# A change to a kernel

A Trainium2 kernel in raw Bass. Each change is traced through the code before it is run; then its result is given, and at the end why.

## The inputs

The reference program's inputs, by name, type and shape:

~~~text
x: float32 [6250, 128]
src: int32 [106250]
dst: int32 [106250]
edge_attr_64: float32 [106250, 64]
edge_weight: float32 [106250]
L0_gnn_W1: float32 [128, 192]
L0_gnn_b1: float32 [128]
L0_gnn_W2: float32 [128, 128]
L0_gnn_b2: float32 [128]
L0_gnn_Wih: float32 [384, 128]
L0_gnn_bih: float32 [384]
L0_gnn_Whh: float32 [384, 128]
L0_gnn_bhh: float32 [384]
L1_gnn_W: float32 [128, 128]
L1_gnn_bias: float32 [128]
L2_gnn_W: float32 [128, 128]
L2_gnn_b: float32 [128]
L2_gnn_prelu_w: float32 [1]
L3_gnn_W1: float32 [128, 256]
L3_gnn_b1: float32 [256]
L3_gnn_W2: float32 [256, 256]
L3_gnn_b2: float32 [256]
L3_gnn_W3: float32 [256, 128]
L3_gnn_b3: float32 [128]
~~~

## The kernel

This version passes the check below. Parts that the changes do not touch are left out, as marked.

~~~python
from contextlib import ExitStack
import concourse.bass as bass
from concourse import mybir
P = 128
N = 6250
E = 106250
FD = 128
ED = 64
HID = 256
NB = (N + P - 1) // P
NP = NB * P
TS = 16
# ... lines 13 to 15 left out
TH = 4
W = 64
HS = T // TH
RING = 8
PAD_NODE = N
CB = 7
CHUNKS = NB // CB
EPS = 1e-5
VT = 20
NK = (NB + 1) // 2
NV = 5
SUBS = -(-NK // 2)
HALF = 7
STAGES = 3
GB = 4
# ... lines 31 to 35 left out
PER_GROUP = 17
EARLY_BY, LATE_BY = 1, 18
# ... lines 38 to 73 left out
def build(nc, a, out):
    with ExitStack() as ctx:
        def sb(name, shape, dt=F32, c=ctx):
            return c.enter_context(nc.sbuf_tensor(name, shape, dt))
        def ps(name, shape, c):
            return c.enter_context(nc.psum_tensor(name, shape, F32))
# ... lines 80 to 89 left out
        tables = [nc.dram_tensor(f"x_table{i}", [NP, 3 * FD], BF16).ap() for i in range(2)]
        tables += [nc.dram_tensor("x_table2", [NP, FD], F32).ap()]
        h_table = nc.dram_tensor("h_table", [NP, HID], F32).ap()
        m_table = nc.dram_tensor("m_table", [NP, FD], F32).ap()
# ... lines 94 to 119 left out
        l3w2 = sb("l3w2", [P, 2, HID])
# ... lines 121 to 126 left out
        rows_a = sb("rows_a", [P, 3 * NP // 2])
# ... lines 128 to 149 left out
        def planes_of(rows):
            return rows[:, 0:3 * NP // 2].bitcast(BF16).rearrange("p (b q f) -> p q b f", q=3, b=NB)
        def triples_of(rows):
            return rows[:, 0:3 * NP // 2].bitcast(BF16).rearrange("p (b c) -> p b c", b=NB)
        with ExitStack() as c:
# ... lines 155 to 176 left out
            with nc.Block() as block:
                @block.sync
                def _(sp):
# ... lines 180 to 186 left out
                    for to, name in loads:
                        sp.dma_start(to[:], a[name]).then_inc(weights_in, 16)
# ... lines 189 to 242 left out
                def _(pe):
# ... lines 244 to 249 left out
                    mm.then_inc(rep_done, 1)
# ... lines 251 to 256 left out
        with ExitStack() as c:
# ... lines 258 to 262 left out
            with nc.Block() as block:
                @block.sync
                def _(sp):
# ... lines 266 to 272 left out
                    sp.wait_ge(left_zero, 16 * (2 * NP // (2 * P)))
                @block.tensor
                def _(pe):
                    pe.wait_ge(xt_in, 16)
                    for q, (j, n) in enumerate(PG):
# ... lines 278 to 282 left out
                        mm.then_inc(p_mul, 1)
# ... lines 284 to 290 left out
        with ExitStack() as c:
# ... lines 292 to 322 left out
            hot = sb("hot", [P, 4, TH, W], F32, c)
# ... lines 324 to 336 left out
            pa = ps("pa", [P, 512], c)
# ... lines 338 to 344 left out
            hot_ready, step_sum, added = sem("hot_ready"), sem("step_sum"), sem("added")
# ... lines 346 to 349 left out
            NARROW = LOWS[0]
# ... lines 351 to 379 left out
            with nc.Block() as block:
                @block.vector
                def _(dve):
# ... lines 383 to 474 left out
                    def message_sum(j):
                        if j >= 4:
                            dve.wait_ge(step_sum, j // 2 - 1)
                        V.tensor_tensor(hot[:, j % 4], per_block(iota_row[:, 0:W], TH),
                                        per_row(local0[:, j * TH:(j + 1) * TH], W), ALU.is_equal).then_inc(hot_ready, 1)
                        dve.wait_ge(gathered[j % RING], 16 * TH * (j // RING + 1))
                        dve.wait_ge(edge_mul, j + 1)
                        V.tensor_tensor(msg[:, j % 4], pm[:, j % 2], ring[:, j % RING], ALU.add).then_inc(pre_done, 1)
                    def add_sums(i):
                        ats = [dve.value_load(first_i[0:1, 2 * i + h:2 * i + h + 1], min_val=0, max_val=NP) for h in range(2)]
                        if i:
                            dve.wait_ge(added, i)
                        dve.wait_ge(step_sum, i + 1)
                        to = [acc[:, bass.ds(at, W)] for at in ats]
                        chain.step(V.tensor_tensor(to[0], to[0], pa[:, 0:W], ALU.add))
                        V.tensor_tensor(to[1], to[1], pa[:, W:2 * W], ALU.add).then_inc(added, 1)
# ... lines 491 to 519 left out
                    dve.wait_ge(added, HS // 2)
# ... lines 521 to 580 left out
                def _(pe):
                    def ranks(u):
# ... lines 583 to 585 left out
                        at = ps_sort[:, 0:VT * NK].rearrange("p (t k) -> p t k", k=NK)
                        nc.tensor.matmul(at, tri_b[:], in_pair[:, :, 0:NK], start=True, stop=False)
                        for t in range(VT - 1):
                            mm = nc.tensor.matmul(at[:, t + 1:VT, :], ones_b[:],
                                                  in_pair[:, t:t + 1, 0:NK].to_broadcast([P, VT - 1 - t, NK]),
                                                  start=False, stop=(t == VT - 2))
                        mm.then_inc(ranked, 1)
                    def sort(u):
                        pe.wait_ge(lots_ready, 2 * u + 2)
                        for t in range(VT):
                            mm = nc.tensor.matmul(ps_sort[:, 0:NV * (NK + 1)], at_rank[:, :, t],
                                                  spread[:, t].rearrange("p v k -> p (v k)"),
                                                  start=(t == 0), stop=(t == VT - 1))
                        mm.then_inc(sorted_, 1)
                    def blocks(n):
# ... lines 601 to 608 left out
                        for j, k in enumerate(sub_pairs(s)):
# ... lines 610 to 614 left out
                            rows = hot_d[:, h, j0 + j, :]
# ... lines 616 to 624 left out
                            mm = nc.tensor.matmul(ps_deg[:, 64 + 4 * u:68 + 4 * u], rows, slots[:, u % 2, 2:NV + 1, k],
                                                  start=False, stop=False)
                            if u >= NARROW:
                                mm.then_inc(filled, 1)
                        if u < NARROW:
                            mm.then_inc(filled, 1)
# ... lines 631 to 634 left out
                        for j, k in enumerate(sub_pairs(s)):
                            for q in range(2):
                                if 2 * k + q < NB:
                                    half = hot_s[:, h, j0 + j, q * P:(q + 1) * P]
                                    for v in range(3):
                                        mm = nc.tensor.matmul(ps_mat[:, f % 3, (2 * j + q) * P:(2 * j + q + 1) * P], half,
                                                              hot_w[:, h, v, j0 + j, :], start=(v == 0), stop=(v == 2))
                        mm.then_inc(filled, 1)
                    def edge_part(j):
# ... lines 644 to 647 left out
                        for t in range(TH):
                            mm = nc.tensor.matmul(pm[:, j % 2, t * FD:(t + 1) * FD],
                                                  edge[:, i % 2, (h * TH + t) * P:(h * TH + t + 1) * P], w1eT[:],
                                                  start=True, stop=True)
                        mm.then_inc(edge_mul, 1)
                    def sum_part(i):
                        pe.wait_ge(msg_done, 2 * i + 2)
                        pe.wait_ge(hot_ready, 2 * i + 2)
                        if i:
                            pe.wait_ge(added, i)
                        for h in range(2):
                            j = 2 * i + h
                            for t in range(TH):
                                mm = nc.tensor.matmul(pa[:, h * W:(h + 1) * W], msg[:, j % 4, t * FD:(t + 1) * FD],
                                                      hot[:, j % 4, t, :], start=(t == 0), stop=(t == TH - 1))
                        mm.then_inc(step_sum, 1)
# ... lines 664 to 690 left out
                def _(act):
                    for n in range(UN):
                        (u, s), q = divmod(n, SUBS), n % STAGES
                        w = sub_cols(s)
                        if n >= STAGES:
                            act.wait_ge(staged_out[q], 16 * sum(stores(i) for i in range(q, n, STAGES)))
# ... lines 697 to 706 left out
                        to = st_cnt[:, q, 1, 0:w] if u < NARROW else st_wt[:, q, 0:w]
                        nc.scalar.copy(to, ps_mat[:, f % 3, 0:w]).then_inc(evicted, 1)
# ... lines 709 to 714 left out
                def _(pool):
# ... lines 716 to 724 left out
                def _(sp):
# ... lines 726 to 743 left out
                    for q in range(STAGES):
                        sp.wait_ge(staged_out[q], 16 * sum(stores(i) for i in range(q, UN, STAGES)))
# ... lines 746 to 749 left out
            with ExitStack() as c2:
                rec_t = sb("rec_t", [P, 8], F32, c2)
                near = sb("near", [P, 3], F32, c2)
# ... lines 753 to 770 left out
                with nc.Block() as block:
                    @block.sync
                    def _(sp):
# ... lines 774 to 780 left out
                    def _(pool):
# ... lines 782 to 791 left out
                    def _(pe):
# ... lines 793 to 797 left out
                        def a_tile(v, t):
# ... lines 799 to 805 left out
                            nc.tensor.matmul(pa[:, 0:P], row1[:], hot2[:, 1, :], start=False, stop=False).then_inc(rest_used, 1)
# ... lines 807 to 812 left out
                    def _(act):
# ... lines 814 to 816 left out
                    def _(dve):
# ... lines 818 to 820 left out
                        def a_tile(v, t):
                            taken_by(dve, rest_in, 16)
                            dve.sem_inc(rest_go, 1)
                            V.tensor_tensor(near[:], rec_t[:, 2:5], iota_blk[:, bass.ds(v, 1)].to_broadcast([P, 3]),
                                            ALU.subtract).then_inc(rest_near, 1)
# ... lines 826 to 834 left out
                        def at_end(v):
# ... lines 836 to 838 left out
                            to = acc[:, bass.ds(v * P, P)]
                            V.tensor_tensor(to, to, pa[:, 0:P], ALU.add).then_inc(rest_near, 1)
# ... lines 841 to 866 left out
        with ExitStack() as c:
# ... lines 868 to 871 left out
            small = sb("small_gru", [P, 4, CB], F32, c)
# ... lines 873 to 880 left out
            with nc.Block() as block:
                @block.tensor
                def _(pe):
                    for n in range(NB):
# ... lines 885 to 892 left out
                        for cols, terms in (
# ... lines 894 to 896 left out
                            for q, (node_part, wt) in enumerate(terms):
                                mm = nc.tensor.matmul(o[:, cols], node_part, wt, start=(q == 0),
                                                      stop=(q == len(terms) - 1))
                        mm.then_inc(conv_done, 1)
                @block.scalar
                def _(act):
                    for ch in range(CHUNKS):
                        at = 4 * ch
                        act.wait_ge(act_in, at + 1)
                        nc.scalar.activation(t1[:, :, 0:2 * FD], t1[:, :, 0:2 * FD], ACT.Sigmoid).then_inc(act_out, 1)
                        act.wait_ge(act_in, at + 2)
                        nc.scalar.activation(t1[:, :, 2 * FD:3 * FD], t1[:, :, 2 * FD:3 * FD], ACT.Tanh).then_inc(act_out, 1)
                        act.wait_ge(act_in, at + 3)
                        nc.scalar.activation(t1[:, :, 0:FD], y2[:, ch % 2], ACT.Square).then_inc(act_out, 1)
                        act.wait_ge(act_in, at + 4)
                        nc.scalar.activation(small[:, 2, :], small[:, 1, :], ACT.Sqrt).then_inc(act_out, 1)
                @block.sync
                def _(sp):
# ... lines 915 to 917 left out
                    for ch in range(CHUNKS + 2):
# ... lines 919 to 923 left out
                        if ch >= 2:
                            js = slice((ch - 2) * CB, (ch - 1) * CB)
# ... lines 926 to 933 left out
                def _(dve):
# ... lines 935 to 940 left out
                    for ch in range(CHUNKS):
                        js = slice(ch * CB, (ch + 1) * CB)
                        xc = x[:, js, :]
                        y = y2[:, ch % 2]
                        at = 4 * ch
# ... lines 946 to 958 left out
                        dve.wait_ge(act_out, at + 1)
                        chain.step(V.tensor_tensor(h_n, h_n, gate_r, ALU.mult))
                        V.tensor_tensor(i_n, i_n, h_n, ALU.add).then_inc(act_in, 1)
                        dve.wait_ge(act_out, at + 2)
# ... lines 963 to 969 left out
                        V.tensor_tensor(y, y, per_row(s_sum, FD), ALU.subtract).then_inc(act_in, 1)
                        dve.wait_ge(act_out, at + 3)
                        chain.step(V.tensor_reduce(s_var, t1[:, :, 0:FD], AX.X, ALU.add))
                        V.tensor_scalar(s_var, s_var, 1.0 / FD, EPS, ALU.mult, ALU.add).then_inc(act_in, 1)
                        dve.wait_ge(act_out, at + 4)
# ... lines 975 to 979 left out
                        chain.step(V.tensor_tensor(rest, y, planes[:, 0, js, :], ALU.subtract))
                        chain.step(V.tensor_copy(planes[:, 1, js, :], rest))
                        chain.step(V.tensor_tensor(rest, rest, planes[:, 1, js, :], ALU.subtract))
                        V.tensor_copy(planes[:, 2, js, :], rest).then_inc(rows_ready, 1)
                        dve.wait_ge(rows_ready, ch + 1)
        clear_sems()
        edge_ctx.close()
        rows_b = sb("rows_b", [P, 2 * NP])
# ... lines 988 to 994 stand in the diff
            stats = [given] if exact else [given[:, q] for q in range(3)]
            MDT = F32 if exact else BF16
            two = kind == "hidden2"
            wide = K * P
            RDT, row_n = (F32, wide) if exact else (BF16, 3 * P)
            low_n, low_js, low_loc, low_at = LOWS[lows], low_steps[lows], low_local[lows], low_first[lows]
            low_groups = list(range(low_n // GB))
            products = [GROUPS - 1] + list(range(low_n // GB, GROUPS - 1))
            dense = len(products)
            if both:
                each = dense / (len(low_groups) + 1)
                mixed = []
# ... lines 1007 to 1010 left out
            has_fwd = [g * GB >= low_n for g in products]
# ... lines 1012 to 1014 left out
            beside = [[] for _ in weights]
            so_far = 0
            for n, w in enumerate(weights):
                so_far += w
                done = sum(len(js) for js in beside)
                beside[n] = [j for j in range(done, min(low_js, so_far * low_js // usable))]
            assert sum(len(js) for js in beside) == low_js
            span = LAP if lows == 1 else low_n * P
            begun = [((p + 1) * CHKS + FIRST, g) for p, g in enumerate(products)]
            fwd_before = [sum(has_fwd[:p]) * CHKS + (ch if has_fwd[p] else 0) for p in range(len(products)) for ch in range(CHKS)]
            fwd_chunks = [n for n in range(len(products) * CHKS) if has_fwd[n // CHKS]]
            if both:
                for n, g in begun:
                    assert g * GB >= low_n or sum(len(js) for js in beside[:n]) >= min(low_js, PER_GROUP * g + LATE_BY)
            if not both:
                free = [p * CHKS + at for p in range(1, len(products) + 1) for at in LATER]
                for q in low_groups:
                    at = next(n for n in free if sum(len(js) for js in beside[:n]) >= min(low_js, PER_GROUP * q + LATE_BY))
                    free = [n for n in free if n > at]
                    begun.append((at, q))
            begun.sort()
            tasks, starts = [g for _, g in begun], [n for n, _ in begun]
            TASKS = len(tasks)
            ENDS = starts[-1] + 5
            if lows == 1:
                for g, n in zip(tasks, starts):
# ... lines 1041 to 1049 stand in the diff
                rev = sb(f"rev_{name}", [P, REVS, CHK, GB * P], BF16, c) if both else None
                once = 1 if exact else 2
                sums = sb(f"sums_{name}", [P, once, K, GB * P], F32, c)
                lefts = 1 if two else 2
                left = sb(f"left_{name}", [P, lefts, K, GB * P], F32, c)
                diag = sb(f"diag_{name}", [P, 2, GB, P], F32, c)
                own = None if exact else sb(f"own_{name}", [P, 2, GB, P], F32, c)
                ys = 1 if kind in ("hidden", "hidden2") else 2
                y2 = sb(f"y_{name}", [P, ys, GB, Fo], F32, c)
                t1 = None if kind in ("hidden", "hidden2") else sb(f"t1_{name}", [P, GB, Fo], F32, c)
# ... lines 1060 to 1071 stand in the diff
                sums_room = sums_room[:, wide:]
                if not exact:
                    sums_room = sums_room.bitcast(BF16)
                hot2 = sums_room[:, 0:kinds * P].rearrange("p (q c) -> p q c", q=kinds)
                row2 = sums_room[:, kinds * P:kinds * (P + row_n)].rearrange("p (q c) -> p q c", q=kinds)
                po = ps(f"po_{name}", [P, 2, K, 512], c)
                pcs = 1 if exact and kind != "last" else 2
# ... lines 1079 to 1085 stand in the diff
                self_ready, taken = sem(f"self_ready_{name}"), sem(f"taken_{name}")
                left_in = [sem(f"left_in_{name}{q}") for q in range(2)]
                conv_done, conv_read = sem(f"conv_done_{name}"), sem(f"conv_read_{name}")
# ... lines 1089 to 1093 left out
                gathered = [sem(f"gathered_{name}{q}") for q in range(RL)]
                hot_ready, step_sum, added = sem(f"hot_ready_{name}"), sem(f"step_sum_{name}"), sem(f"added_{name}")
# ... lines 1096 to 1103 left out
                mid_ready, planes_ready = sem(f"mid_ready_{name}"), sem(f"planes_ready_{name}")
                near_at = 4 if both else 5 + lows
                EARLY = 2 if exact else CHKS + 1
                assert exact or sum(len(js) for js in beside[:EARLY - 1]) <= RL
                def blocks_in(g):
                    return min(GB, NB - g * GB)
                def nodes_of(g):
# ... lines 1111 to 1116 stand in the diff
                    return rounds, tiles
                def at_task(n):
                    return [(f, n - at) for f, at in enumerate(starts) if 0 <= n - at < 5]
                def steps_at(n):
                    return beside[n] if n < len(beside) else []
                with nc.Block() as block:
                    @block.sync
                    def _(sp):
# ... lines 1125 to 1146 left out
                    def _(pool):
                        def rest():
                            rounds, tiles = rest_counts(pool)
                            def a_round(v):
                                def a_tile(t):
                                    taken_by(pool, rest_go, 1)
                                    pool.sem_inc(passed, 1)
                                    for q in range(kinds):
                                        at = kinds - 1 - q
                                        pool.indirect_dma_start(
                                            row2[:, q, :], None, table,
                                            bass.IndirectOffsetOnAxis(rec_t[:, at:at + 1].bitcast(U32), 0)
# ... lines 1159 to 1162 left out
                            reg_loop(pool, rounds, a_round)
                        def rows_of_step(j):
                            if j >= RL:
# ... lines 1166 to 1172 stand in the diff
                        for j in range(ahead):
                            rows_of_step(j)
                        rest()
                        for j in range(ahead, low_js):
                            rows_of_step(j)
                    @block.tensor
                    def _(pe):
                        free_at_first(pe, rest_used)
                        def rest():
                            rounds, tiles = rest_counts(pe)
                            def a_round(v):
                                def a_tile(t):
                                    taken_by(pe, rest_got, 1)
                                    taken_by(pe, rest_hot, kinds)
                                    for q in range(kinds):
                                        for k in range(row_n // P):
                                            o = k if exact else 0
                                            mm = nc.tensor.matmul(pl[:, o * P:(o + 1) * P], row2[:, q, k * P:(k + 1) * P],
                                                                  hot2[:, q, :], start=False, stop=False)
                                    mm.then_inc(rest_used, 1)
# ... lines 1193 to 1195 left out
                                nc.tensor.matmul(pl[:, 0:wide], zero[:, 0:P], zero[:, 0:wide], start=False,
# ... lines 1197 to 1199 left out
                        def half_step(j):
                            pe.wait_ge(hot_ready, j + 1)
                            if exact:
# ... lines 1203 to 1215 stand in the diff
                            p, ch = divmod(n, CHKS)
                            g = products[p]
                            steps = steps_at(n)
# ... lines 1219 to 1227 left out
                            if ch == 0 and p >= 2:
                                pe.wait_ge(taken, sum(at < n for at in starts))
                            for j in range(CHK):
# ... lines 1231 to 1235 left out
                                for k in range(K):
                                    for q, rows in enumerate(stats):
                                        mm = nc.tensor.matmul(
# ... lines 1239 to 1241 left out
                                if j == CHK - 1:
                                    mm.then_inc(chunk_used, 1)
# ... lines 1244 to 1246 left out
                        def own_part(f, b, alone):
# ... lines 1248 to 1252 left out
                            for k in range(K):
                                for d in range(nb):
                                    rows = given[:, g * GB + d, k * P:(k + 1) * P] if exact else own[:, f % 2, d, :]
                                    mm = nc.tensor.matmul(po[:, b, k, d * P:(d + 1) * P], rows, diag[:, f % 2, d, :],
                                                          start=alone, stop=(alone or d == nb - 1))
                            mm.then_inc(summed, 1)
                        def conv(f):
# ... lines 1260 to 1264 left out
                            for d in range(blocks_in(tasks[f])):
                                o = pc[:, f % pcs, d * Fo:(d + 1) * Fo]
                                if kind == "last":
                                    mm = nc.tensor.transpose(o, sums[:, f % once, 0, d * P:(d + 1) * P], ident[:])
                                else:
                                    for k in range(K):
                                        mm = nc.tensor.matmul(o, sums[:, f % once, k, d * P:(d + 1) * P], wts[k],
                                                              start=(k == 0), stop=(k == K - 1))
                            mm.then_inc(conv_done, 1)
                        def turn(f):
                            pe.wait_ge(y_ready, f + 1)
                            for k in range(2):
                                for d in range(blocks_in(tasks[f])):
                                    mm = nc.tensor.transpose(pc[:, 0, (k * GB + d) * P:(k * GB + d + 1) * P],
                                                             y2[:, f % ys, d, k * P:(k + 1) * P], ident[:])
                            mm.then_inc(turned, 1)
                        def widths(f):
# ... lines 1282 to 1284 left out
                            for d in range(blocks_in(tasks[f])):
                                for k in range(2):
                                    mm = nc.tensor.matmul(pw[:, d * P:(d + 1) * P], y_t[:, k, d * P:(d + 1) * P],
                                                          l3w3[:, k, :], start=(k == 0), stop=(k == 1))
                            mm.then_inc(wide_done, 1)
# ... lines 1290 to 1308 left out
                    def _(act):
                        rounds, tiles = rest_counts(act)
                        free_at_first(act, rest_free)
                        def a_round(v):
# ... lines 1313 to 1318 left out
                            act.dma_start(left_sum[:, 0:K, bass.ds(v * P, P)], rest_s).then_inc(rest_out, 16)
# ... lines 1320 to 1322 left out
                        def load_left(f):
                            g = tasks[f]
                            nb = blocks_in(g)
                            if f >= lefts:
                                act.wait_ge(taken, f - lefts + 1)
                            act.dma_start(left[:, f % lefts, :, 0:nb * P], left_sum[:, 0:K, g * GB * P:(g * GB + nb) * P]
# ... lines 1329 to 1343 stand in the diff
                            act.wait_ge(rows_ready, f + 1)
                            if kind == "last":
                                if nb * P + g * GB * P <= N:
                                    act.dma_start(out[g * GB * P:(g * GB + nb) * P, :].rearrange("(b p) f -> p b f", p=P),
                                                  x[:, js, :]).then_inc(rows_out[f % 2], 16)
                                else:
                                    act.dma_start(out[g * GB * P:N, :], x[0:N - g * GB * P, g * GB, :]
# ... lines 1351 to 1359 left out
                        for n in range(ENDS):
# ... lines 1361 to 1365 left out
                            for f, piece in at_task(n):
# ... lines 1367 to 1379 left out
                                if kind in ("relu", "prelu", "last") and piece == 3:
                                    act.wait_ge(act_in, 2 * f + 2)
                                    nc.scalar.activation(small[:, 2, 0:nb], small[:, 1, 0:nb], ACT.Sqrt).then_inc(act_out, 1)
                                if piece == 4:
                                    store(f)
                        act.wait_ge(rows_out[0], 16 * ((TASKS + 1) // 2))
                        act.wait_ge(rows_out[1], 16 * (TASKS // 2))
                    @block.vector
# ... lines 1388 to 1393 stand in the diff
                            def a_round(v):
                                def a_tile(t):
                                    taken_by(dve, rest_in, 16)
                                    dve.sem_inc(rest_go, 1)
                                    V.tensor_tensor(near[:, 0:kinds], rec_t[:, near_at:near_at + kinds],
                                                    iota_blk[:, bass.ds(v, 1)].to_broadcast([P, kinds]),
                                                    ALU.subtract).then_inc(rest_near, 1)
# ... lines 1401 to 1408 left out
                                V.tensor_copy(rest_s, pl[:, 0:wide].rearrange("p (k c) -> p k c", c=P)).then_inc(rest_near, 1)
# ... lines 1410 to 1413 left out
                        def low_hots(j):
                            ts = slice(j * TH, (j + 1) * TH)
                            if j >= HL:
                                dve.wait_ge(step_sum, j - HL + 1)
                            V.tensor_tensor(hot[:, j % HL], per_block(iota_row[:, 0:W], TH), per_row(low_loc[:, ts], W),
                                            ALU.is_equal).then_inc(hot_ready, 1)
# ... lines 1420 to 1440 stand in the diff
                            if f >= 2:
                                dve.wait_ge(summed, f - 1)
                            mark = V.tensor_tensor(diag[:, f % 2, 0:nb, :], per_block(ident[:], nb),
                                                   per_row(self_n[:, js], P), ALU.mult)
                            if not exact:
                                mark = V.tensor_tensor(own[:, f % 2, 0:nb, :], x[:, js, :], per_row(dis_in[:, js], FD), ALU.mult)
                            mark.then_inc(self_ready, 1)
                        def add_rev(n):
# ... lines 1449 to 1452 left out
                            to = mat[:, m % slots, 0:nb]
                            V.tensor_tensor(to, to, rev[:, n % REVS, :, 0:nb * P].rearrange("p s (d c) -> p d s c", c=P),
                                            ALU.add).then_inc(chunk_ready, 1)
# ... lines 1456 to 1461 stand in the diff
                            mark = V.tensor_tensor(s, po[:, b, :, 0:nb * P], left[:, f % lefts, :, 0:nb * P], ALU.add)
                            if is_low(g):
                                chain.step(mark)
                                dve.wait_ge(added, min(low_js, PER_GROUP * g + LATE_BY))
                                at = g * GB * P % span
                                mark = V.tensor_tensor(s, s, acc[:, :, at:at + nb * P], ALU.add)
# ... lines 1468 to 1474 stand in the diff
                                    end += W
                                chain.step(V.memset(acc[:, :, at:end], 0.0))
                        def finish(f):
                            nb, js = blocks_in(tasks[f]), nodes_of(tasks[f])
                            xc = x[:, js, :]
# ... lines 1480 to 1483 left out
                            V.tensor_tensor(y, pc[:, f % pcs, 0:nb * Fo].rearrange("p (b f) -> p b f", f=Fo),
                                            per_row(dis_in[:, js], Fo), ALU.mult).then_inc(conv_read, 1)
                            dve.wait_ge(conv_read, f + 1)
                            chain.step(V.tensor_tensor(y, y, per_block(bias, nb), ALU.add))
                            if kind == "hidden":
                                chain.step(V.tensor_scalar(y, y, 0.0, None, ALU.max))
                                V.tensor_tensor(made[:, js, :], y, per_row(dis_out[:, js], Fo), ALU.mult).then_inc(rows_ready, 1)
# ... lines 1491 to 1504 left out
                            V.tensor_tensor(y, y, per_row(s_sum, FD), ALU.subtract).then_inc(act_in, 1)
                        def finish_norm(f):
                            nb, js = blocks_in(tasks[f]), nodes_of(tasks[f])
# ... lines 1508 to 1519 left out
                            if kind == "prelu":
                                V.tensor_tensor(made[:, js, :], xc, per_row(dis_out[:, js], FD), ALU.mult).then_inc(rows_ready, 1)
# ... lines 1522 to 1525 left out
                            chain.step(V.tensor_copy(made[:, 1, js, :], t))
                            chain.step(V.tensor_tensor(t, t, made[:, 1, js, :], ALU.subtract))
                            V.tensor_copy(made[:, 2, js, :], t).then_inc(rows_ready, 1)
                            dve.wait_ge(rows_ready, f + 1)
                        def finish_wide(f):
                            nb, js = blocks_in(tasks[f]), nodes_of(tasks[f])
                            dve.wait_ge(wide_done, f + 1)
# ... lines 1533 to 1539 stand in the diff
                            add_rev(1)
                        own_rows(0)
                        for n in range(ENDS):
                            if n == EARLY - 1:
                                rest()
                                if exact:
# ... lines 1546 to 1550 left out
                                    take(f, (p - 1) % 2)
                                    if f + 1 < TASKS:
                                        own_rows(f + 1)
# ... lines 1554 to 1564 stand in the diff
                                if piece == FINISH:
                                    finish(f)
                                if two and piece == 2:
                                    finish_wide(f)
# ... lines 1569 to 1587 stand in the diff
    from concourse.bass_utils import run_bass_kernel_spmd
    i = {k: np.asarray(v) for k, v in inputs.items()}
    def padded(v, n, fill):
# ... lines 1591 to 1632 left out
~~~

## The check

Each version is built for the chip and then run in the instruction-level simulator with its race detector on. The run must end, and the outputs must be finite and agree with the reference within bounds. A version can fail by a data race, a semaphore race, a deadlock, NaN or inf, wrong values, a read of memory that it has not written, or a refusal by the build. The simulator fills memory that was never written with NaN and refuses most reads of bytes that still belong to an earlier tile. The race detector takes semaphore waits and drains, with what follows from them, as order. Queue order serves between TensorE's matmuls and transposes, except in the row-tile case below; on another engine it does not order a compute instruction's write after an earlier compute instruction's read, whatever the distance. It also counts as data races, when nothing orders them, two engines on one PSUM bank and 32-partition quadrant, reads included; two matmuls from different row tiles of one tiling mode into one bank and quadrant; and two Pool instructions in which different Q7 cores both read or both write the same 16 partitions, the cores being counted from each operand's start partition. A wait on an engine's compute instruction covers its earlier compute instructions. Most reads of SBUF or PSUM bytes last written under another tensor's name are refused, padding included.

## Change 1, to the kernel above

~~~diff
--- before.py
+++ after.py
@@ -988,7 +988,7 @@
         def rows_of(rows, width):
             return rows[:, 0:NB * width].rearrange("p (b f) -> p b f", f=width)
         def layer(name, kind, K, Fo, given, mats, self_n, dis_in, bias, dis_out, wts, table, table_out, made, stored, slots,
-                  lows, spare):
+                  lows, ring_rooms, split_rooms):
             both = len(mats) == 2
             exact = kind not in ("relu", "prelu")
             weighted = exact
@@ -1041,9 +1041,10 @@
                     if g * GB < low_n:
                         assert sum(len(js) for js in beside[:n]) < PER_GROUP * (g + LAP // (GB * P)) - EARLY_BY
             FINISH = 1 if kind in ("hidden", "hidden2") else 2
-            RL = 3 if two else 4
-            HL = 2 if two else 4
-            pas = 1 if two else 3
+            RL = len(ring_rooms)
+            HL, HOTS_AHEAD = (3, 1) if two else (8, 3)
+            SPLITS = 2 if two else 2 + len(split_rooms)
+            PAS, LAG = (4, 2) if two else (9, 3)
             with ExitStack() as c:
                 mat = sb(f"mat_{name}", [P, slots, GB, CHK, P], MDT, c)
                 REVS = 3
@@ -1060,12 +1061,12 @@
                 small = sb(f"small_{name}", [P, 4, GB], F32, c)
                 y_t = sb(f"yt_{name}", [P, 2, GB * P], F32, c) if two else None
                 acc = sb(f"acc_{name}", [P, K, span + W], F32, c)
-                room = spare[:, 0:RL * TH * wide] if exact else spare[:, 0:RL * TH * row_n // 2].bitcast(BF16)
-                ring = room.rearrange("p (q t f) -> p q t f", q=RL, t=TH)
+                ring = [(room if exact else room.bitcast(BF16)).rearrange("p (t f) -> p t f", t=TH) for room in ring_rooms]
                 hot = sb(f"hot_{name}", [P, HL, TH, W], BF16, c)
-                split = sb(f"split_{name}", [P, 2, 3, TH, wide], BF16, c) if exact else None
+                split = [sb(f"split{q}_{name}", [P, 3, TH, wide], BF16, c)[:] for q in range(2)] if exact else []
+                split += [room.bitcast(BF16).rearrange("p (v t f) -> p v t f", v=3, t=TH) for room in split_rooms]
                 rec_t = sb(f"rec_{name}", [P, 8], F32, c)
-                near = sb(f"near_{name}", [P, 2], F32, c)
+                near = small[:, 0, 0:2]
                 kinds = 2 if both else 1
                 sums_room = sums[:].rearrange("p q k c -> p (q k c)")
                 rest_s = sums_room[:, 0:wide].rearrange("p (k c) -> p k c", c=P)
@@ -1079,7 +1080,8 @@
                 pc = ps(f"pc_{name}", [P, pcs, Fo * GB], c)
                 pw = ps(f"pw_{name}", [P, 512], c) if two else None
                 pl = ps(f"pl_{name}", [P, 512], c)
-                pa = pl[:].unsqueeze(1) if two else ps(f"pa_{name}", [P, pas, 512], c)
+                pa = pl[:].unsqueeze(1) if two else ps(f"pa_{name}", [P, 3, 512], c)
+                banks = 1 if two else 3
                 mat_in = [sem(f"mat_in_{name}{q}") for q in range(slots)]
                 rev_in = [sem(f"rev_in_{name}{q}") for q in range(REVS)]
                 summed, chunk_ready, chunk_used = sem(f"summed_{name}"), sem(f"chunk_ready_{name}"), sem(f"chunk_used_{name}")
@@ -1111,6 +1113,9 @@
                     return slice(g * GB, g * GB + blocks_in(g))
                 def is_low(g):
                     return g * GB < low_n
+                def sum_room(j):
+                    r = j % PAS
+                    return pa[:, r % banks, (r // banks) * K * W:(r // banks + 1) * K * W]
                 def rest_counts(eng):
                     rounds = eng.value_load(left_i[0:1, 0:1], min_val=1, max_val=NB)
                     tiles = eng.value_load(left_i[0:1, 2:3], min_val=1, max_val=T)
@@ -1166,7 +1171,7 @@
                                 wait_apart(pool, planes_ready if exact else step_sum, j - RL + 1, passed)
                             for t in range(TH):
                                 pool.indirect_dma_start(
-                                    ring[:, j % RL, t, :], None, table,
+                                    ring[j % RL][:, t, :], None, table,
                                     bass.IndirectOffsetOnAxis(low_src[:, j * TH + t:j * TH + t + 1].bitcast(U32), 0)
                                 ).then_inc(gathered[j % RL], 16)
                         ahead = 0 if exact else RL
@@ -1203,13 +1208,14 @@
                                 pe.wait_ge(planes_ready, j + 1)
                             else:
                                 pe.wait_ge(gathered[j % RL], 16 * TH * (j // RL + 1))
-                            if j >= pas:
-                                pe.wait_ge(added, j - pas + 1)
+                            if j >= PAS:
+                                pe.wait_ge(added, j - PAS + 1)
+                            to = sum_room(j)
                             for k in range(K):
                                 for t in range(TH):
                                     for v in range(3):
-                                        rows = split[:, j % 2, v, t, k * P:(k + 1) * P] if exact else ring[:, j % RL, t, v * P:(v + 1) * P]
-                                        mm = nc.tensor.matmul(pa[:, j % pas, k * W:(k + 1) * W], rows, hot[:, j % HL, t, :],
+                                        rows = split[j % SPLITS][:, v, t, k * P:(k + 1) * P] if exact else ring[j % RL][:, t, v * P:(v + 1) * P]
+                                        mm = nc.tensor.matmul(to[:, k * W:(k + 1) * W], rows, hot[:, j % HL, t, :],
                                                               start=(t == 0 and v == 0), stop=(t == TH - 1 and v == 2))
                             mm.then_inc(step_sum, 1)
                         def chunk(n):
@@ -1329,15 +1335,15 @@
                                           ).then_inc(left_in[f % 2], 16)
                         def high(j):
                             act.wait_ge(gathered[j % RL], 16 * TH * (j // RL + 1))
-                            if j >= 2:
-                                act.wait_ge(step_sum, j - 1)
+                            if j >= SPLITS:
+                                act.wait_ge(step_sum, j - SPLITS + 1)
                             for t in range(TH):
-                                part = nc.scalar.activation(split[:, j % 2, 0, t, :], ring[:, j % RL, t, :], ACT.Copy,
+                                part = nc.scalar.activation(split[j % SPLITS][:, 0, t, :], ring[j % RL][:, t, :], ACT.Copy,
                                                             scale=low_weight[:, j * TH + t:j * TH + t + 1])
                             part.then_inc(high_ready, 1)
                         def mid(j):
                             act.wait_ge(high_off, j + 1)
-                            nc.scalar.copy(split[:, j % 2, 1], ring[:, j % RL]).then_inc(mid_ready, 1)
+                            nc.scalar.copy(split[j % SPLITS][:, 1], ring[j % RL]).then_inc(mid_ready, 1)
                         def store(f):
                             g = tasks[f]
                             nb, js = blocks_in(g), nodes_of(g)
@@ -1388,6 +1394,7 @@
                     def _(dve):
                         chain = Chain(dve, d_dve)
                         V = nc.vector
+                        begun_adds = [0]
                         def rest():
                             rounds, tiles = rest_counts(dve)
                             free_at_first(dve, rest_read)
@@ -1420,21 +1427,25 @@
                         def off_high(j):
                             dve.wait_ge(high_ready, j + 1)
                             for t in range(TH):
-                                row = ring[:, j % RL, t, :]
+                                row = ring[j % RL][:, t, :]
                                 part = V.scalar_tensor_tensor(out=row, in0=row, scalar=low_weight[:, j * TH + t:j * TH + t + 1],
-                                                              in1=split[:, j % 2, 0, t, :], op0=ALU.mult, op1=ALU.subtract)
+                                                              in1=split[j % SPLITS][:, 0, t, :], op0=ALU.mult, op1=ALU.subtract)
                             part.then_inc(high_off, 1)
                         def last_plane(j):
                             dve.wait_ge(mid_ready, j + 1)
-                            V.tensor_tensor(split[:, j % 2, 2], ring[:, j % RL], split[:, j % 2, 1],
+                            V.tensor_tensor(split[j % SPLITS][:, 2], ring[j % RL], split[j % SPLITS][:, 1],
                                             ALU.subtract).then_inc(planes_ready, 1)
+                        def add_until(end):
+                            while begun_adds[0] < end:
+                                add_sums(begun_adds[0])
+                                begun_adds[0] += 1
                         def add_sums(j):
                             at = dve.value_load(low_at[0:1, j:j + 1], min_val=0, max_val=span)
                             if j:
                                 dve.wait_ge(added, j)
                             dve.wait_ge(step_sum, j + 1)
                             to = acc[:, :, bass.ds(at, W)]
-                            V.tensor_tensor(to, to, pa[:, j % pas, 0:K * W].rearrange("p (k c) -> p k c", c=W),
+                            V.tensor_tensor(to, to, sum_room(j).rearrange("p (k c) -> p k c", c=W),
                                             ALU.add).then_inc(added, 1)
                         def own_rows(f):
                             nb, js = blocks_in(tasks[f]), nodes_of(tasks[f])
@@ -1456,6 +1467,8 @@
                         def take(f, b):
                             g = tasks[f]
                             nb = blocks_in(g)
+                            if is_low(g):
+                                add_until(min(low_js, PER_GROUP * g + LATE_BY))
                             dve.wait_ge(summed, f + 1)
                             dve.wait_ge(left_in[f % 2], 16 * (f // 2 + 1))
                             s = sums[:, f % once, :, 0:nb * P]
@@ -1468,7 +1481,7 @@
                             mark.then_inc(taken, 1)
                             if is_low(g) and lows == 1 and (g + 1) * GB < low_n:
                                 dve.wait_ge(taken, f + 1)
-                                dve.wait_ge(added, sum(len(js) for js in beside[:starts[f]]))
+                                dve.wait_ge(added, begun_adds[0])
                                 end = at + nb * P
                                 if end == span:
                                     chain.step(V.tensor_tensor(acc[:, :, 0:W], acc[:, :, 0:W], acc[:, :, span:], ALU.add))
@@ -1533,7 +1546,7 @@
                             V.tensor_tensor(made[:, js, :], pw[:, 0:nb * P].rearrange("p (b f) -> p b f", f=FD),
                                             per_row(dis_out[:, js], FD), ALU.mult).then_inc(rows_ready, 1)
                         chain.step(V.memset(acc[:], 0.0))
-                        for j in range(HL - 1):
+                        for j in range(HOTS_AHEAD):
                             low_hots(j)
                         if both:
                             add_rev(0)
@@ -1554,11 +1567,11 @@
                             if both and n + 2 in fwd_chunks:
                                 add_rev(n + 2)
                             for j in steps_at(n):
-                                if j + HL - 1 < low_js:
-                                    low_hots(j + HL - 1)
+                                if j + HOTS_AHEAD < low_js:
+                                    low_hots(j + HOTS_AHEAD)
                                 if exact and j + 1 < low_js:
                                     off_high(j + 1)
-                                add_sums(j)
+                                add_until(j + 1 - LAG)
                                 if exact and j + 1 < low_js:
                                     last_plane(j + 1)
                             for f, piece in at_task(n):
@@ -1569,19 +1582,23 @@
                                 if piece == 3 and kind in ("relu", "prelu", "last"):
                                     finish_norm(f)
             clear_sems()
-        def spare_of(rows, used):
-            return rows[:, used:used + 3 * NP // 2 - NP]
-        spare_a, spare_b = spare_of(rows_a, NP), spare_of(rows_b, 3 * NP // 2)
+        def rooms_of(rows, at, end, size):
+            return [rows[:, q:q + size] for q in range(at, end - size + 1, size)]
+        step_planes, step_rows = TH * 3 * P // 2, TH * P
+        a_end, b_end = 3 * NP // 2, 2 * NP
         layer("l1", "relu", 1, FD, planes_of(rows_a), (counts_fwd, counts_rev), self1, dis1, l1b, dis2, [l1w[:]],
-              tables[0], tables[1], planes_of(rows_b), triples_of(rows_b), 3, 0, spare_b)
+              tables[0], tables[1], planes_of(rows_b), triples_of(rows_b), 3, 0, rooms_of(rows_b, a_end, b_end, step_planes), [])
         layer("l2", "prelu", 1, FD, planes_of(rows_b), (counts_fwd,), self2, dis2, l2b, dis3, [l2w[:]],
-              tables[1], tables[2], rows_of(rows_a, FD), rows_of(rows_a, FD), 3, 0, spare_b)
+              tables[1], tables[2], rows_of(rows_a, FD), rows_of(rows_a, FD), 6, 0,
+              rooms_of(rows_b, a_end, b_end, step_planes) + rooms_of(rows_a, NP, a_end, step_planes), [])
         layer("l3a", "hidden", 1, HID, rows_of(rows_a, FD), (weights_fwd,), self3, dis3, l3b1, dis3, [l3w1[:]],
-              tables[2], h_table, rows_of(rows_b, HID), rows_of(rows_b, HID), 3, 0, spare_a)
+              tables[2], h_table, rows_of(rows_b, HID), rows_of(rows_b, HID), 3, 0, rooms_of(rows_a, NP, a_end, step_rows), [])
         layer("l3b", "hidden2", 2, HID, rows_of(rows_b, HID), (weights_fwd,), self3, dis3, l3b2, dis3,
-              [l3w2[:, 0, :], l3w2[:, 1, :]], h_table, m_table, rows_of(rows_a, FD), rows_of(rows_a, FD), 2, 1, spare_a)
+              [l3w2[:, 0, :], l3w2[:, 1, :]], h_table, m_table, rows_of(rows_a, FD), rows_of(rows_a, FD), 2, 1,
+              rooms_of(rows_a, NP, a_end, 2 * step_rows), [])
         layer("l3c", "last", 1, FD, rows_of(rows_a, FD), (weights_fwd,), self3, dis3, l3b3, None, None,
-              m_table, None, None, None, 3, 0, spare_a)
+              m_table, None, None, None, 3, 0, rooms_of(rows_a, NP, a_end, step_rows),
+              rooms_of(rows_b, 0, 3 * step_planes, step_planes))
 def kernel(**inputs):
     import numpy as np
     import concourse.bacc as bacc
~~~

### Trace

1. Hunks in order.
- Signature: `spare` becomes `ring_rooms, split_rooms`.
- `RL = len(ring_rooms)`; `HL, HOTS_AHEAD` = (3,1) or (8,3); `SPLITS`; `PAS, LAG` = (4,2) or (9,3).
- `ring` and `split` become lists; `near = small[:, 0, 0:2]`.
- `pa` is `pl` (one bank) for `two`, otherwise three banks; `banks` = 1 or 3.
- `sum_room(j)` picks bank `r % banks`, columns `(r // banks) * K * W`, with r = j % PAS.
- Pool gather: index form only.
- `half_step`: waits `added >= j - PAS + 1`, writes `sum_room(j)`.
- `high`, `mid`, `off_high`, `last_plane`: slot `j % SPLITS`, wait `step_sum >= j - SPLITS + 1`.
- `begun_adds`, `add_until`; `add_sums` reads `sum_room(j)`.
- `take`: `add_until` for low groups; `added` wait on `begun_adds[0]`.
- Main loop: hots `HOTS_AHEAD` ahead, `add_until(j + 1 - LAG)`.
- Calls: rooms cut from `rows_a` and `rows_b`; l2 `slots` goes from 3 to 6.

2. Ring rooms. NP = 6272, `a_end` = 9408, `b_end` = 12544, `step_planes` = 768, `step_rows` = 512.
- l1: starts 9408, 10176, 10944, 11712, so RL = 4. As bf16 a room is 1536 = 4 × 384, matching `row_n`.
- l2: four more rooms from `rows_a` 6272 to 9344, RL = 8. `made` covers `rows_a[0:6272]` and `given` covers `rows_b[0:9408]`, so both are disjoint from the rooms.
- l3a, l3c: six rooms of 512, RL = 6. l3b: three rooms of 1024 = 4 × 256, RL = 3.
- Refill waits `j - RL + 1` on `step_sum` or `planes_ready`, and readers wait `gathered[j % RL] >= 16 * TH * (j // RL + 1)`. Each slot has its own semaphore, and the gather writes each room under its tensor's name before any read.
- `assert exact or sum(...) <= RL`: l1 keeps 4 and l2 rises to 8, so the assertion only loosens.

3. Splits. l3c gets `rows_b` 0, 768, 1536, so SPLITS = 5; the others have 2. A room is 1536 bf16 = 3 × 4 × 128. l3c's operands lie in `rows_a`, so the start of `rows_b` is free. `high(5)` waits `step_sum >= 1`, after TensorE read slot 0. Planes 1 and 2 follow through `high_ready`, `high_off` and `mid_ready`. VectorE's read of plane 1 in `last_plane(0)` precedes `step_sum` 1 through `planes_ready`. The slot is ordered.

4. Hots. `low_hots(j)` waits `step_sum >= j - HL + 1`. At step j VectorE issues `low_hots(j + 3)`, needing `step_sum >= j - 4` (HL 8), or `low_hots(j + 1)`, needing `j - 1` (HL 3). Both are earlier steps, so no cycle arises here.

5. PSUM shape. PAS 9: r = 8 gives bank 2, columns 128:192. `two`: K·W = 128, r = 3 gives columns 384:512 of `pl`, in range. Each k group opens with `start` and closes before the next opens, so only bits of finished groups are cleared. The values survive. `pa` takes three banks as before.

6. Is a bank read by VectorE while TensorE writes it? The Trainium skill, "PSUM — Partial Sum Buffer", states that two engines on one bank and quadrant collide even at disjoint columns. Both accesses here cover all 128 partitions. Layer l1, PAS = 9, banks = 3:

- `half_step(0)` writes bank 0, columns 0:64, and increments `step_sum` to 1.
- `half_step(3)` writes bank 0, columns 64:128. `j >= PAS` is false, so there is no wait on `added`.
- `add_sums(0)` reads bank 0, columns 0:64. It is first issued at step j = 3 by `add_until(1)`, and waits only `step_sum >= 1`.

Read before write? `half_step(3)` waits `hot_ready >= 4` and `gathered[3]`. `low_hots(3)` is issued at step 0, before `add_sums(0)`, so that increment does not cover the read. `gathered[3]` comes from a gather with j < RL that waits on nothing from VectorE.

Write before read? Before `add_sums(0)`, VectorE has issued `low_hots` up to 6. With HL = 8 none of these waits on `step_sum`. It knows only `step_sum >= 1`, while the write completes at 4.

7. Does an indirect wait order the pair? `add_rev` increments `chunk_ready` and `chunk` increments `chunk_used`; the waits on them are in lines that are left out. In the printed loop `add_rev(n + 2)` is issued before the steps of trip n, so its increment does not cover `add_sums` of the same trip. It could order the read only before TensorE work some chunks later. For the other direction, `add_rev` can wait only on earlier chunks, three `rev` slots or three `mat` slots back. Step 3 belongs to trip n for both engines, and neither chain reaches across that trip.

8. Middle and last trips, l1. `add_sums(20)`: r = 2, bank 2, issued at step 23. `half_step(23)`: r = 5, bank 2, waits `added >= 15` only. VectorE has by then waited in `low_hots(26)` for `step_sum >= 19` and in the add for 21, never 24. With LAG = 3 and banks = 3, the add of step j − 3 is always paired with the write of step j on the same bank. The old `pe.wait_ge(added, j - pas + 1)` with `pas` = 3 gave exactly this order, and it is now six steps looser. The pair is unordered on nearly every step up to the last.

9. Exact layers. In l3a, step j issues `add_until(j - 2)` before `last_plane(j + 1)`. `add_sums(0)` is issued at step 3, after `last_plane(3)` of step 2. `half_step(3)` waits `planes_ready >= 4`, which precedes the add. However, `off_high(4)` waits on `high(4)`, which waited `step_sum >= 3`, not 4. The conflict stands. In l3b all four rooms share `pl`: `add_sums(0)` at step 2 runs against `half_step(2)` in the same bank.

10. `near` in `small[:, 0, 0:2]`. VectorE writes it in `rest()` before use. The printed users of `small` touch rows 1 and 2; a row 0 user would be in lines 1491 to 1504, left out. `finish` runs at least a product of chunks after `rest()`, through `Chain` waits on the same engine.

11. Trailing adds. The last LAG adds are issued only by `take` of a low group with `PER_GROUP * g + LATE_BY >= low_js`. `low_js` and `low_n` are left out, so this is not settled. `added >= begun_adds[0]` waits only on adds already issued and can be met.

12. Space. l2's `mat` grows by three slots and `hot` grows from 2 KiB to 4 KiB per partition. `CHK` is left out, so no total can be formed.

13. Weighing. The bank conflict of steps 6 and 8 follows from printed lines, needs no particular timing for a detector that goes by waits, and is met in l1, the first changed layer, from step 3 on. A refusal for space would come earlier but is only possible; missing trailing adds would show later as values. The forecast is a data race on a `pa` bank between `half_step` and `add_sums`.

Verdict before the run: it fails with a data race (chance of passing: 6 in 100).

### Result

The version failed with a data race.

~~~text
PsumBankConflict: PSUM bank conflict (core 0): DVE READ(pa_l1) and the earlier PE WRITE(pa_l1) both use PSUM bank 5, partitions 0-31, and nothing orders them: the earlier instruction is PE instruction #15518 and engine DVE is only synchronized with PE instructions through #15494.
Prior Instruction I-39920 :  PE Matmult out=[dt.float32@pa_l1_set+64:[[1536, 128], [1, 64]]] in=[dt.bfloat16@hot_l1_set+960:[[2048, 128], [1, 64]], dt.bfloat16@rows_b_set+24832:[[25088, 128], [1, 128]]] start_tensor_calc=False stop_tensor_calc=True tile_size=(128, 128) tile_position=(0, 0)  update:S[step_sum_l1]++1
Current Instruction I-43074 : DVE TensorTensor out=[dt.float32@acc_l1_set:R[DVE_tmp_43077][[2112, 128], [1, 64]]] in=[dt.float32@acc_l1_set:R[DVE_tmp_43077][[2112, 128], [1, 64]], dt.float32@pa_l1_set:[[1536, 128], [1, 64]]] op=AluOpType.add  update:S[added_l1]++1
~~~

## Trying a fix

Steps 6, 8 and 9 found it: PE #15518 writes `pa_l1_set+64` in bank 5, DVE reads column 0, synchronized only through #15494. One live room per bank is needed: `PAS` 3, or 1 on `pl`, where `LAG` 2 would then deadlock behind `off_high`.

~~~diff
--- before.py
+++ after.py
@@ -1045,5 +1045,5 @@
             HL, HOTS_AHEAD = (3, 1) if two else (8, 3)
             SPLITS = 2 if two else 2 + len(split_rooms)
-            PAS, LAG = (4, 2) if two else (9, 3)
+            PAS, LAG = (1, 1) if two else (3, 2)
             with ExitStack() as c:
                 mat = sb(f"mat_{name}", [P, slots, GB, CHK, P], MDT, c)
~~~

`half_step(j)` now waits for the previous read of its bank, and `add_sums(j)` waits for its write, so both directions are ordered. With `LAG` 2, the add of j - 3 is issued at step j - 1, beside the `last_plane(j)` that exact layers need anyway. `l3b` returns to one add per step. Left-out loop lines could still hide a deadlock with `take`, and the trailing adds of later layers remain unproven, but neither seems likely. Chance of passing: 80 in 100.

The patched version passed the check.

The passing run confirms that the patch cures the fault, in both directions and without a deadlock; it was not run on a chip. "One live room per bank is needed" is too strong: rooms may share a bank if it is filled before any read and rewritten only after all its adds. "`l3b` returns to one add per step" is also loose: `LAG` 2 issued one add per step too, and what changes is that a step's sum is added one step later instead of two. Given up are six of nine rooms, three of four in `l3b`, and one step of `LAG`. The room counts are again those from before the change, so of its PSUM part a lag of 2, and of 1 in `l3b`, remains. Rings, splits and hots stay; no run tested them alone.

## Why change 1 failed

The deciding rule is in the Trainium skill, "PSUM — Partial Sum Buffer": a bank and quadrant are the unit of conflict, and disjoint columns do not separate two engines. Before the change each live step owned a bank, and the wait on `added` ordered its reuse.

A chip is harmed whenever the two accesses overlap: that page reports `PSUM_COLLISION` and wrong read data (not run).

The trace in hindsight. Step 6 decided it and named the right pair. One claim there is likely false: "It knows only `step_sum >= 1`". Steps 1 to 3 hold 36 matmuls, yet VectorE is synchronized through an instruction only 24 before the write, likely by a left-out wait; that still falls short of the write.

Steps 7, 10 and 11 rested on left-out lines. The message confirms step 7's finding of no indirect order for the pair that it names, and the build settles step 12: the space sufficed. The patched version keeps `near` in `small` and passed, so step 10's doubt met no fault. Its claim that `finish` runs at least a product of chunks after `rest()` is not supported for l1 and l2: there `rest()` is issued at n = `CHKS` and a `finish` at n = `CHKS + FIRST + 2` at the earliest for the first product, and `FIRST` is left out. For step 11, the patched version's values agreed with a lag of 2, and of 1 in `l3b`; the lags of 3 and 2 of change 1 were not run to the end.

To carry over. When several accumulation results are packed into column ranges of one PSUM bank, list for each bank and 32-partition quadrant the TensorE writes and the accesses by VectorE or ScalarE, and check that waits, directly or through other waits, order every pair of two engines. A wait counted per column slot does not by itself order the bank.
